# A change to a kernel

A Trainium2 kernel in raw Bass. Each change is traced through the code before it is run; then its result is given, and at the end why.

## The inputs

From the reference program:

~~~python
kernel_name = 'mk_gnn_preln_d1_gnn_r32_a978c8'
~~~

The reference program's inputs, by name, type and shape:

~~~text
x: float32 [3125, 64]
src: int32 [100000]
dst: int32 [100000]
edge_attr_64: float32 [100000, 64]
L0_gnn_enc_node_w: float32 [64, 64]
L0_gnn_enc_node_b: float32 [64]
L0_gnn_enc_edge_w: float32 [64, 64]
L0_gnn_enc_edge_b: float32 [64]
L0_gnn_ln_g: float32 [4, 64]
L0_gnn_ln_b: float32 [4, 64]
L0_gnn_mlp1_w: float32 [4, 64, 128]
L0_gnn_mlp1_b: float32 [4, 128]
L0_gnn_mlp_ln_g: float32 [4, 128]
L0_gnn_mlp_ln_b: float32 [4, 128]
L0_gnn_mlp2_w: float32 [4, 128, 64]
L0_gnn_mlp2_b: float32 [4, 64]
L0_gnn_t: float32 [4]
~~~

## The kernel

This version passes the check below. Parts that the changes do not touch are left out, as marked.

~~~python
import concourse.bass as bass
from concourse import mybir
from contextlib import ExitStack
F32 = mybir.dt.float32
BF16 = mybir.dt.bfloat16
I32 = mybir.dt.int32
U32 = mybir.dt.uint32
ALU = mybir.AluOpType
ACT = mybir.ActivationFunctionType
AX = mybir.AxisListType
N, H, E, L = 3125, 64, 100000, 4
H2 = 2 * H
MSG_EPS, DEN_EPS, LN_EPS = 1e-07, 1e-16, 1e-05
ROUND = 12582912.0
FAR = -1.0e30
P = 128
SUB = 4
CH = P * SUB
NCH = 98
HALF = NCH * CH
HALF_AT = E - HALF
# ... lines 22 to 24 left out
SW_SHIFT = HALF - HALF_AT
NP, NK = 125, 25
assert NP * NK == N
WIDTHS = (3, 4, 4, 4, 4, 4, 2)
GW = max(WIDTHS)
GROUPS = [(sum(WIDTHS[:j]), w) for j, w in enumerate(WIDTHS)]
assert sum(WIDTHS) == NK
NG = len(GROUPS)
ECOLS = E // NP
HB = 10
NHB = ECOLS // HB
assert NHB % 2 == 0 and NHB * HB == ECOLS and NHB <= NCH - 4
SB = 500
NSB = E // SB
assert NSB * SB == E
EMPTY_ROW = 2 * HALF
PRE = 2
RING = 7
USES = NCH // RING
# ... lines 44 to 50 stand in the diff
        ctx.enter_context(nc.allow_non_contiguous_dma(reason="columns of parameters"))
        def sb(name, shape, dt=F32):
            return ctx.enter_context(nc.sbuf_tensor(name, shape, dt))
        def pb(name, shape, dt=F32):
            return ctx.enter_context(nc.psum_tensor(name, shape, dt))
        def sem(name):
            return ctx.enter_context(nc.semaphore(name))
        z_rows = nc.dram_tensor("z_rows", (N, H), F32, kind="Internal").ap()
        sw_rows = nc.dram_tensor("sw_rows", (2 * HALF + 1, 2 * H), F32, kind="Internal").ap()
        max_cols = nc.dram_tensor("max_cols", (H, HALF), F32, kind="Internal").ap()
        e_cols = nc.dram_tensor("e_cols", (NCH, P, CH), F32, kind="Internal").ap()
        rank_of = nc.dram_tensor("rank_of", (E,), I32, kind="Internal").ap()
        src_sorted = nc.dram_tensor("src_sorted", (E, 1), I32, kind="Internal").ap()
        dst_sorted = nc.dram_tensor("dst_sorted", (E, 1), I32, kind="Internal").ap()
        attr_sorted = nc.dram_tensor("attr_sorted", (E, H), F32, kind="Internal").ap()
        ident = sb("ident", [P, P])
        chunk_sel = sb("chunk_sel", [NCH, NCH], BF16)
        below = sb("below", [NP, NP])
        edge_w2 = sb("edge_w2", [P, P])
        edge_b2 = sb("edge_b2", [P, 1])
        t_all = sb("t_all", [P, L])
        enc_wb = sb("enc_wb", [H + 1, H])
        w1b = sb("w1b", [H + 1, L, H2])
        w2_all = sb("w2_all", [H2, L, H])
# ... lines 75 to 81 stand in the diff
        w1_now = sb("w1_now", [H + 1, H2])
        w2_now = sb("w2_now", [H2, H])
        g1_now = sb("g1_now", [H2, 1])
        bb1_now = sb("bb1_now", [H2, 1])
        lng_now = sb("lng_now", [NP, H])
# ... lines 87 to 93 stand in the diff
        def two(name, shape, dt=F32):
            return [sb(f"{name}{s}", shape, dt) for s in range(2)]
        attr_in = two("attr_in", [P, SUB, 2, H])
        attr_t = sb("attr_t", [P, CH])
        e_in = [sb(f"e_in{b}", [P, CH]) for b in range(RING)]
        zsrc = [sb(f"zsrc{b}", [P, SUB, 2, H]) for b in range(RING)]
        r = two("r", [P, CH])
        u = two("u", [P, CH])
        decay = two("decay", [P, CH])
        M = two("M", [P, CH + 1])
        S = two("S", [P, CH])
        W = two("W", [P, CH])
        sw_out = two("sw_out", [P, 2, SUB, 2, H])
        seam_m = sb("seam_m", [H, 2])
        seam_x = sb("seam_x", [H, 1])
# ... lines 109 to 115 stand in the diff
        agg = two("agg", [NP, GW, H])
        rden = sb("rden", [NP, GW, H])
# ... lines 118 to 124 left out
        w1_mean = sb("w1_mean", [H + 1, L])
        w2_mean = sb("w2_mean", [H2, L])
        b2_mean = sb("b2_mean", [NP, L])
        eps_col = sb("eps_col", [P, 1])
# ... lines 129 to 135 left out
        count_i = sb("count_i", [NP, NP], I32)
        count_b = sb("count_b", [NP, NP], BF16)
# ... lines 138 to 140 left out
        hist_sum = sb("hist_sum", [NP, 1])
        cum = sb("cum", [NP, NK])
# ... lines 143 to 149 stand in the diff
        drop_flag = sb("drop_flag", [1, 1])
        unsorted_i = sb("unsorted_i", [1, 1], I32)
        node_i = sb("node_i", [NP, NK], I32)
        node_f = sb("node_f", [NP, NK])
        dst_all = sb("dst_all", [NP, SB], I32)
# ... lines 155 to 175 left out
        pA = pb("pA", [P, CH])
        pH = pb("pH", [P, CH])
        pX = [pb(f"pX{s}", [P, CH]) for s in range(2)]
        pR = [pb(f"pR{s}", [P, CH]) for s in range(2)]
        pT = [pb(f"pT{s}", [P, CH]) for s in range(2)]
# ... lines 181 to 183 left out
        consts = sem("consts")
        dve_consts = sem("dve_consts")
# ... lines 186 to 199 stand in the diff
        e_stored = [sem(f"e_stored{b}") for b in range(RING)]
        gathered = [sem(f"gathered{b}") for b in range(RING)]
        m_stored = [sem(f"m_stored{s}") for s in range(2)]
        sw_stored = [sem(f"sw_stored{s}") for s in range(2)]
# ... lines 204 to 217 left out
        s_done = sem("s_done")
        rex_done = sem("rex_done")
# ... lines 220 to 226 stand in the diff
        node_t_sb = sem("node_t_sb")
        y_mm = sem("y_mm")
# ... lines 229 to 232 left out
        o_mm = sem("o_mm")
        hres_done = sem("hres_done")
# ... lines 235 to 241 stand in the diff
        def value(engine, v):
            return v if isinstance(v, int) else engine.snap(v)
        def edge_rows(ap, h, first):
            return ap[bass.ds(first, CH), :].rearrange("(p t) c -> p t c", t=SUB)
        block = ctx.enter_context(nc.Block())
        @block.sync
        def _(sp):
            sp.dma_start(x_in[:, :, :], x.rearrange("(p k) c -> p k c", k=NK)).then_inc(x_loaded, 16)
            def load_windows(table, signal):
                for h in range(2):
                    first = h * HALF_AT
                    sp.dma_start(dst_win[:, h, 1:], table[first:first + HALF].rearrange("(q j) -> q j", j=CH)).then_inc(signal, 16)
                    tail = table[first:first + HALF - CH].rearrange("(q j) -> q j", j=CH)
                    sp.dma_start(dst_win[1:NCH, h, 0:1], tail[:, CH - 1:CH]).then_inc(signal, 16)
                sp.dma_start(seam_dst[:, :], table[HALF_AT - 1:HALF_AT + 1][None, :].to_broadcast([H, 2])).then_inc(signal, 16)
            def load_src(table, signal):
                for h in range(2):
                    sp.dma_start(src_win[:, h, :], table[h * HALF_AT:h * HALF_AT + HALF].rearrange("(q j) -> q j", j=CH)).then_inc(signal, 16)
# ... lines 260 to 264 left out
            with sp.If(unsorted != 0):
                sp.sem_inc(rank_stored, 16)
                for sweep in range(2):
                    with sp.Fori(0, NSB) as b:
                        turn = sp.snap(b + sweep * NSB)
                        sp.wait_ge(block_seen, turn + 1)
                        sp.sem_inc(sp_passed, 1)
                        sp.dma_start(dst_all[:, :], dst[bass.ds(b * SB, SB)][None, :].to_broadcast([NP, SB])).then_inc(block_in, 16)
                        if sweep:
                            sp.wait_ge(rank_ready, b + 1)
                            sp.sem_inc(sp_passed, 1)
                            sp.dma_start(rank_of[bass.ds(b * SB, SB)][None, :], rank_row[:, :]).then_inc(rank_stored, 16)
# ... lines 277 to 279 left out
                with sp.Fori(0, ECOLS) as c:
                    sp.wait_ge(move_free, c + 1)
                    sp.sem_inc(sp_passed, 1)
                    sp.dma_start(move_attr[:, :], attr.rearrange("(p c) h -> p c h", c=ECOLS)[:, bass.ds(c, 1), :].rearrange("p o h -> p (o h)")).then_inc(move_in, 16)
# ... lines 284 to 287 left out
            for s in range(2):
                sp.sem_inc(m_stored[s], 16)
                sp.sem_inc(sw_stored[s], 32)
            def load_attr(table, c):
                for h in range(2):
                    sp.dma_start(attr_in[c % 2][:, :, h, :], edge_rows(table, h, h * HALF_AT + c * CH)).then_inc(attr_loaded[c % 2], 16)
            def load_e(c):
                sp.dma_start(e_in[c % RING][:, :], e_cols[c, :, :]).then_inc(e_loaded[c % RING], 16)
            def store_m(g0, c):
                sp.wait_ge(m_done, done(g0 + c))
                sp.dma_start(max_cols[:, c * CH:(c + 1) * CH], M[c % 2][H:P, 1:CH + 1]).then_inc(m_stored[c % 2], 16)
            def store_sw(g0, c):
                sp.wait_ge(back_sb, 2 * g0 + 2 * (c + 1 + PRE))
                for h in range(2):
                    sp.dma_start(edge_rows(sw_rows, h, c * CH + h * HALF).rearrange("p t c -> p (t c)"),
                                 sw_out[c % 2][:, h, :, :, :].rearrange("p t s c -> p (t s c)")).then_inc(sw_stored[c % 2], 16)
            def first_layer(table):
# ... lines 305 to 315 left out
                        store_sw(0, c - 2)
                for c in range(AHEAD):
# ... lines 318 to 326 stand in the diff
                first_layer(attr)
            def next_layer(g0):
# ... lines 329 to 335 left out
            def end_layer(l, g0, seam_at):
# ... lines 337 to 339 left out
                if seam_at is None:
                    sp.wait_ge(seam_known, 1)
                    seam_at = sp.value_load(seam_end[0:1, 0:1], min_val=0, max_val=HALF - 1)
                q = value(sp, l * (NCH // 2))
                for s in range(2):
                    sp.wait_ge(sw_stored[s], q * 32 + 32 * (NCH // 2 + 1))
                    sp.wait_ge(m_stored[s], q * 16 + 16 * (NCH // 2 + 1))
                sp.sem_inc(sp_passed, 1)
# ... lines 348 to 370 stand in the diff
            pool.memset(below[:, :], 0.0).then_inc(consts, 1)
            pool.memset(chunk_sel[:, :], 0.0).then_inc(consts, 1)
            pool.wait_ge(consts, 3)
            pool.affine_select(out=ident[:, :], in_=ident[:, :], compare_op=ALU.not_equal, fill=1.0, base=0,
                               pattern=[[-1, P]], channel_multiplier=1).then_inc(consts, 1)
            pool.affine_select(out=below[:, :], in_=below[:, :], compare_op=ALU.is_ge, fill=1.0, base=0,
# ... lines 377 to 382 left out
            unsorted = pool.value_load(unsorted_i[0:1, 0:1], min_val=0, max_val=1)
            with pool.If(unsorted != 0):
                pool.sem_inc(move_free, 1)
                with pool.Fori(0, ECOLS) as c:
                    pool.wait_ge(move_in, c * 16 + 16)
                    pool.wait_ge(move_ready, c + 1)
                    pool.sem_inc(pool_passed, 1)
                    for table, rows in ((attr_sorted, move_attr), (src_sorted, move_src), (dst_sorted, move_dst)):
                        pool.indirect_dma_start(table, bass.IndirectOffsetOnAxis(move_rank[:, :].bitcast(U32), 0),
                                                rows[:, :], None).then_inc(moved, 16)
                    pool.wait_ge(moved, c * 48 + 48)
# ... lines 394 to 400 stand in the diff
                    if c >= RING or not first_layer:
                        pool.wait_ge(x_mm, done(g0 + (c - RING)))
                        pool.sem_inc(pool_passed, 1)
                    for h in range(2):
                        for t4 in range(SUB):
                            pool.indirect_dma_start(
                                zsrc[c % RING][:, t4, h, :], None, z_rows,
# ... lines 408 to 414 stand in the diff
                        pool.indirect_dma_start(
                            node_sw[:, k, :, :].rearrange("p s c -> p (s c)"), None, sw_rows,
                            bass.IndirectOffsetOnAxis(row_idx[:, k:k + 1].bitcast(U32), 0)).then_inc(node_in[j], 16)
            layer(0, first_layer=True)
            with pool.Fori(1, L) as l:
                layer(l)
        @block.scalar
        def _(act):
            for h in range(2):
                rows = slice(h * H, h * H + H)
                act.dma_start(edge_b2[rows, :], edge_b[:, None]).then_inc(par_in, 16)
            act.dma_start(t_all[:, :], t[None, :].to_broadcast([P, L])).then_inc(par_in, 16)
# ... lines 427 to 433 left out
            for all_, dram in ((lng_all, ln_g), (lnb_all, ln_b)):
                act.dma_start(all_[:, 0:L - 1, :], dram[None, 1:L, :].to_broadcast([NP, L - 1, H])).then_inc(par_in, 16)
                act.dma_start(all_[:, L - 1:L, :], dram[None, 0:1, :].to_broadcast([NP, 1, H])).then_inc(par_in, 16)
            act.dma_start(b2_all[:, :, :], b2[None, :, :].to_broadcast([NP, L, H])).then_inc(par_in, 16)
# ... lines 438 to 442 left out
            act.activation(scr2[:, :], scr[:, :], ACT.Sqrt, bias=eps_col[0:NP, :]).then_inc(enc_in, 1)
            for j, (k0, w) in enumerate(GROUPS):
# ... lines 445 to 447 left out
                act.activation(node_t[j % 2][0:H, 0:w * NP], (pA, pH)[j % 2][0:H, 0:w * NP], ACT.Copy).then_inc(enc_sb, 1)
            act.sem_inc(attr_sb, PRE)
            act.sem_inc(r_done, PRE)
            act.sem_inc(u_done, PRE)
            act.sem_inc(u_ps_done, PRE)
            act.sem_inc(decay_done, PRE)
            act.sem_inc(ex_done, PRE)
            act.sem_inc(back_sb, 2 * PRE)
            act.sem_inc(node_t_sb, PRE)
            act.sem_inc(sd1_done, PRE)
            act.sem_inc(hid_done, PRE)
            act.sem_inc(sd2_done, PRE)
            def layer(l, first_layer=False):
# ... lines 461 to 470 left out
                def messages(c):
# ... lines 472 to 474 left out
                    act.activation(r[s][:, :], pX[s][:, :], ACT.Relu).then_inc(r_done, 1)
# ... lines 476 to 483 left out
                def copy_out(c):
                    act.wait_ge(sw_stored[c % 2], q0 * 32 + (c // 2 + 1) * 32)
                    for b in range(2):
                        act.wait_ge(back_tp, 2 * g0 + 2 * c + (2 * PRE + b + 1))
                        act.activation(sw_out[c % 2][:, :, 2 * b:2 * b + 2, :, :].rearrange("p h t s c -> p (t s) h c"),
                                       pT[b][:, :].rearrange("p (a h c) -> p a h c", a=4, h=2), ACT.Copy).then_inc(back_sb, 1)
# ... lines 490 to 492 left out
                for c in range(NCH):
                    messages(c)
                    if first_layer and c + 1 < NCH:
# ... lines 496 to 498 left out
                    if first_layer and c + 1 < NCH:
                        edge_embedding(c + 1)
                    exps(c)
# ... lines 502 to 507 stand in the diff
                    act.wait_ge(y_mm, done(G0 + (j - 2)))
                    w = GROUPS[j][1]
                    act.activation(node_t[j % 2][0:H, 0:w * NP], (pA, pH)[j % 2][0:H, 0:w * NP], ACT.Copy).then_inc(node_t_sb, 1)
                def deviation1(j):
                    act.wait_ge(y_mm, done(G0 + j))
                    w = GROUPS[j][1]
# ... lines 514 to 517 left out
                    act.wait_ge(sum1_done, G0 + (j + 1))
                    act.activation(sd1[j % 2][:, 0:w], sum1[j % 2][:, 0:w], ACT.Sqrt, bias=eps_col[0:NP, :],
                                   scale=1.0 / H2).then_inc(sd1_done, 1)
                def deviation2(j):
                    act.wait_ge(hres_done, done(G0 + j))
                    k0, w = GROUPS[j]
                    for k in range(w):
                        last = act.activation(sq2[j % 2][:, k, :], hres[:, k0 + k, :], ACT.Square,
                                              accum_out=sum2[j % 2][:, k:k + 1])
                    last.then_inc(sum2_done, 1)
                    act.wait_ge(sum2_done, G0 + (j + 1))
                    act.activation(sd2[j % 2][:, 0:w], sum2[j % 2][:, 0:w], ACT.Sqrt, bias=eps_col[0:NP, :],
                                   scale=1.0 / H).then_inc(sd2_done, 1)
                def hidden(j):
                    act.wait_ge(hat_tp, done(G0 + j))
                    act.wait_ge(o_mm, done(G0 + (j - 2)))
# ... lines 534 to 539 stand in the diff
                for j in range(NG + 1):
                    if j < NG:
                        hidden(j)
                    if j + 1 < NG:
                        deviation1(j + 1)
                    if j + 2 < NG:
# ... lines 546 to 551 stand in the diff
        @block.tensor
        def _(pe):
# ... lines 554 to 556 left out
            for j, (k0, w) in enumerate(GROUPS):
# ... lines 558 to 564 left out
                if j >= 2:
                    pe.wait_ge(enc_out, j - 1)
# ... lines 567 to 570 left out
                if j == 0:
                    pe.wait_ge(order_step, 1)
                    pe.transpose(pT[0][0:1, 0:NCH], drop_col[:, :], ident[0:NCH, 0:NCH]).then_inc(order_tp, 1)
            pe.wait_ge(order_known, 1)
            unsorted = pe.value_load(unsorted_i[0:1, 0:1], min_val=0, max_val=1)
            with pe.If(unsorted != 0):
                pe.wait_ge(rank_base, 1)
                pe.matmul(pH[0:NP, 0:1], below[:, :], row_count[:, :], start=True, stop=True).then_inc(rank_base_mm, 1)
                with pe.Fori(0, NSB) as b:
                    pe.wait_ge(rank_summed, b + 1)
                    pe.matmul(pT[0][0:1, 0:SB], ones_col[:, :], rank_part[:, :], start=True, stop=True).then_inc(rank_mm, 1)
            pe.sem_inc(attr_tp, PRE)
            pe.sem_inc(x_mm, PRE)
            pe.sem_inc(back_tp, 2 * PRE)
            pe.sem_inc(node_tp, PRE)
            pe.sem_inc(y_mm, PRE)
            pe.sem_inc(hat_tp, PRE)
            pe.sem_inc(o_mm, PRE)
            pe.wait_ge(src_f_ready, 1)
            for h in range(2):
                for t4 in range(SUB):
                    last = pe.transpose(pR[h][:, t4 * NCH:(t4 + 1) * NCH], drops[:, h, t4:CH:SUB], ident[0:NCH, 0:NCH])
# ... lines 593 to 602 stand in the diff
                        pe.wait_ge(e_ready, c)
                    for t4 in range(SUB):
                        last = pe.transpose(pA[:, t4:CH:SUB], attr_in[c % 2][:, t4, :, :].rearrange("p h c -> p (h c)"), ident[:, :])
# ... lines 606 to 614 left out
                def add_edges(c):
                    if first_layer:
                        pe.wait_ge(e_ready, c + 1)
                    else:
                        pe.wait_ge(e_loaded[c % RING], value(pe, (l - 1) * (16 * USES)) + 16 * (c // RING + 1))
                    pe.wait_ge(sw_done, done(g0 + (c - 2)))
                    pe.matmul(pX[c % 2][:, :], ident[:, :], e_in[c % RING][:, :], start=True, stop=False, skip_group_check=True)
                def add_nodes(c):
                    pe.wait_ge(gathered[c % RING], value(pe, l * (128 * USES)) + 128 * (c // RING + 1))
# ... lines 624 to 627 left out
                def back(c):
                    pe.wait_ge(sw_done, done(g0 + c))
                    for b in range(2):
                        pe.wait_ge(back_sb, 2 * g0 + 2 * c + (2 * PRE + b - 1))
# ... lines 632 to 649 left out
                for c in range(NCH):
# ... lines 651 to 655 left out
                    if first_layer and c + 1 < NCH:
                        edge_linear(c + 1)
                    if first_layer and 0 <= c - 1 - HOT_AT < NHB:
                        count_nodes(c - 1 - HOT_AT)
                    if first_layer and c - 1 - HOT_AT == NHB:
                        pe.matmul(pH[0:NP, 0:NK], zeros_b[:, :], zeros_b[:, 0:NK], start=False, stop=True,
                                  **hist_mm).then_inc(hist_done, 1)
                    if first_layer and c - 1 - HOT_AT == NHB + 1:
                        pe.wait_ge(cum_step, 1)
# ... lines 665 to 675 stand in the diff
                    pe.wait_ge(agg_done, done(G0 + j))
                    pe.wait_ge(node_t_sb, done(G0 + (j - 2)))
                    pe.sem_inc(pe_passed, 1)
                    for k in range(w):
                        last = pe.transpose((pA, pH)[j % 2][0:H, k * NP:(k + 1) * NP], agg[j % 2][:, k, :], ident[0:NP, 0:NP])
                    last.then_inc(node_tp, 1)
                def linear1(j):
                    k0, w = GROUPS[j]
                    pe.wait_ge(node_t_sb, done(G0 + j))
                    pe.wait_ge(y_hat_done, done(G0 + (j - 2)))
                    for k in range(w):
                        last = pe.matmul(pX[j % 2][0:NP, k * H2:(k + 1) * H2], node_t[j % 2][:, k * NP:(k + 1) * NP],
                                         w1_now[:, :], start=True, stop=True)
                    last.then_inc(y_mm, 1)
# ... lines 690 to 698 stand in the diff
                    last.then_inc(hat_tp, 1)
                def linear2(j):
                    k0, w = GROUPS[j]
                    pe.wait_ge(hid_done, done(G0 + j))
                    pe.wait_ge(hres_done, done(G0 + (j - 2)))
# ... lines 704 to 710 left out
                for j in range(NG):
# ... lines 712 to 714 left out
                    if j + 2 < NG:
                        to_channels(j + 2)
                    linear2(j)
            layer(0, first_layer=True)
            with pe.Fori(1, L) as l:
                layer(l)
        @block.vector
        def _(dve):
            v = nc.vector
            v.memset(edge_w2[:, :], 0.0).then_inc(dve_consts, 1)
# ... lines 725 to 731 stand in the diff
            dve.wait_ge(x_loaded, 16)
            for k in range(NK):
                v.bn_stats(stats_all[:, k, :], x_in[:, k, :])
# ... lines 735 to 738 left out
            v.tensor_copy(scr[:, :], mv_all[:, :, 1]).then_inc(enc_in, 1)
            dve.wait_ge(enc_in, 2)
            v.reciprocal(scr2[:, :], scr2[:, :])
# ... lines 742 to 752 left out
            v.tensor_reduce(drop_col[:, :], drops[:, :, :], AX.XY, ALU.max).then_inc(order_step, 1)
            for j, (k0, w) in enumerate(GROUPS):
                dve.wait_ge(enc_mm, j + 1)
                last = v.tensor_copy(z[:, k0:k0 + w, :], pX[j % 2][0:NP, 0:w * H].rearrange("p (k c) -> p k c", c=H))
                last.then_inc(enc_out, 1)
                if j == 0:
                    dve.wait_ge(order_tp, 1)
                    v.tensor_reduce(drop_flag[:, :], pT[0][0:1, 0:NCH], AX.X, ALU.max)
# ... lines 761 to 767 stand in the diff
                v.memset(S[s][:, :], 0.0)
                v.memset(W[s][:, :], 0.0)
            dve.wait_ge(order_known, 1)
            unsorted = dve.value_load(unsorted_i[0:1, 0:1], min_val=0, max_val=1)
            with dve.If(unsorted != 0):
# ... lines 773 to 797 left out
                with dve.Fori(0, NSB) as b:
# ... lines 799 to 812 left out
                    dve.sem_inc(rank_summed, 1)
                    dve.wait_ge(rank_mm, b + 1)
                    dve.wait_ge(rank_stored, b * 16 + 16)
                    v.tensor_copy(rank_row[:, :], pT[0][0:1, 0:SB]).then_inc(rank_ready, 1)
# ... lines 817 to 833 left out
            v.tensor_scalar(fall_sb[:, :, :], dst_d[:, :, :], FAR, None, ALU.mult).then_inc(fall_ready, 1)
# ... lines 835 to 846 left out
            v.scalar_tensor_tensor(out=lo_b[:, :], in0=hi_f[:, :], scalar=-float(NK), in1=dst_f[:, :], op0=ALU.mult, op1=ALU.add)
            dve.drain()
            dve.wait_ge(par_in, 16 * N_PAR)
            for counter in (m_done, d_done, dm_done, um_done, s_done, rex_done, sw_done, agg_done, y_hat_done, hres_done):
                dve.sem_inc(counter, PRE)
            for mean, weight, n in ((w1_mean, w1b, H2), (w2_mean, w2_all, H), (b2_mean, b2_all, H)):
                v.tensor_reduce(mean[:, :], weight[:, :, :], AX.X, ALU.add)
                dve.drain()
                v.tensor_scalar(mean[:, :], mean[:, :], 1.0 / n, None, ALU.mult)
# ... lines 856 to 862 stand in the diff
                v.tensor_copy(w2_now[:, :], w2_all[:, one, :].rearrange("p o n -> p (o n)"))
                v.tensor_copy(g1_now[:, :], g1_all[:, one])
                v.tensor_copy(bb1_now[:, :], bb1_all[:, one])
                v.tensor_copy(lng_now[:, :], lng_all[:, one, :].rearrange("p o n -> p (o n)"))
                v.tensor_copy(lnb_now[:, :], lnb_all[:, one, :].rearrange("p o n -> p (o n)"))
                dve.drain().then_inc(layer_par, 1)
                v.tensor_tensor(hres[:, :, :], hres[:, :, :], b2_all[:, one, :].to_broadcast([NP, NK, H]), ALU.add)
                g0, q0 = value(dve, l * NCH), value(dve, l * (NCH // 2))
                def running_max(c):
# ... lines 872 to 875 left out
                    v.tensor_tensor_scan(M[s][:, 1:CH + 1], pR[s][:, :], u[s][:, :], M[s1][:, CH:CH + 1], ALU.add, ALU.max).then_inc(m_done, 1)
                    dve.wait_ge(m_done, done(g0 + c))
                    v.tensor_tensor(pR[s][:, :], pR[s][:, :], M[s][:, 0:CH], ALU.add).then_inc(d_done, 1)
                    dve.wait_ge(d_done, done(g0 + c))
                    v.tensor_tensor(pR[s][:, :], pR[s][:, :], M[s][:, 1:CH + 1], ALU.subtract).then_inc(dm_done, 1)
                    dve.wait_ge(u_ps_done, done(g0 + c))
                    v.tensor_tensor(pX[s][:, :], pX[s][:, :], M[s][:, 1:CH + 1], ALU.subtract).then_inc(um_done, 1)
                def running_sums(c):
# ... lines 884 to 887 left out
                    dve.wait_ge(back_tp, 2 * g0 + 2 * c + (2 * PRE - 2))
                    v.tensor_tensor_scan(S[s][:, :], decay[s][:, :], pX[s][:, :], S[s1][:, CH - 1:CH], ALU.mult, ALU.add).then_inc(s_done, 1)
                    dve.wait_ge(s_done, done(g0 + c))
                    v.tensor_tensor(pX[s][:, :], r[s][:, :], pX[s][:, :], ALU.mult).then_inc(rex_done, 1)
                    dve.wait_ge(rex_done, done(g0 + c))
                    v.tensor_tensor_scan(W[s][:, :], decay[s][:, :], pX[s][:, :], W[s1][:, CH - 1:CH], ALU.mult, ALU.add).then_inc(sw_done, 1)
                def node_one_hots(n):
# ... lines 895 to 899 left out
                    v.tensor_tensor(hot_lo[n % 2][:, :, :], count_b[:, None, 0:NK].to_broadcast([NP, HB, NK]),
                                    lo_b[:, cols][:, :, None].to_broadcast([NP, HB, NK]), ALU.is_equal).then_inc(hot_ready, 1)
                def node_ends_1():
# ... lines 903 to 905 left out
                    v.tensor_reduce(hist_sum[:, :], hist[:, :], AX.X, ALU.add).then_inc(cum_step, 1)
                    v.memset(scr[:, :], 0.0)
                    dve.drain()
                    v.tensor_tensor_scan(cum[:, :], hist[:, :], scr[:, :], 0.0, ALU.add, ALU.add)
                    v.tensor_scalar(has_edges[:, :], hist[:, :], 0.0, None, ALU.is_gt)
                def node_ends_2():
                    dve.wait_ge(cum_mm, 1)
                    dve.drain()
                    v.tensor_scalar(cum[:, :], cum[:, :], pH[0:NP, 64:65], None, ALU.add)
                    dve.drain()
                    v.tensor_scalar(scr[:, :], cum[:, :], float(HALF_AT), 1e9, ALU.is_le, ALU.mult)
                    dve.drain()
# ... lines 918 to 943 stand in the diff
                        node_one_hots(c - HOT_AT)
                    running_sums(c)
                    if first_layer and c - HOT_AT == NHB + 1:
                        node_ends_1()
                    if first_layer and c - HOT_AT == NHB + 2:
# ... lines 949 to 954 stand in the diff
                v.tensor_tensor(seam_m[:, 0:1], M[last_s][0:H, CUT_COL + 1:CUT_COL + 2], seam_fall[:, :], ALU.add)
# ... lines 956 to 958 left out
                v.tensor_scalar(seam_m[:, :], seam_m[:, :], seam_x[:, :], None, ALU.subtract).then_inc(seam_max, 1)
                dve.wait_ge(seam_exp, l + 1)
                v.tensor_scalar(seam_sw1[:, :], seam_sw1[:, :], seam_e[:, 1:2], None, ALU.mult)
                dve.drain()
# ... lines 963 to 969 stand in the diff
                    ks = slice(k0, k0 + w)
# ... lines 971 to 984 stand in the diff
                    dve.wait_ge(hat_tp, done(G0 + (j - 2)))
                    v.reciprocal(rs1[j % 2][:, 0:w], sd1[j % 2][:, 0:w])
                    dve.drain()
                    v.tensor_tensor(y_hat[j % 2][:, 0:w, :], pX[j % 2][0:NP, 0:w * H2].rearrange("p (k c) -> p k c", c=H2),
                                    rs1[j % 2][:, 0:w, None].to_broadcast([NP, w, H2]), ALU.mult).then_inc(y_hat_done, 1)
                def residual(j):
                    k0, w = GROUPS[j]
                    ks = slice(k0, k0 + w)
                    dve.wait_ge(o_mm, done(G0 + j))
                    v.tensor_tensor(hres[:, ks, :], pR[j % 2][0:NP, 0:w * H].rearrange("p (k c) -> p k c", c=H), hres[:, ks, :],
                                    ALU.add).then_inc(hres_done, 1)
                def norm2(j):
                    k0, w = GROUPS[j]
                    ks = slice(k0, k0 + w)
                    dve.wait_ge(sd2_done, done(G0 + j))
                    v.reciprocal(rs2[j % 2][:, 0:w], sd2[j % 2][:, 0:w])
                    dve.drain()
                    for k in range(w):
# ... lines 1003 to 1011 stand in the diff
                aggregate(2)
                for j in range(NG + 1):
                    if j >= 1:
                        residual(j - 1)
                    if j + 1 < NG:
                        norm1(j + 1)
                    if j >= 2:
                        norm2(j - 2)
# ... lines 1020 to 1030 stand in the diff
def kernel(**inputs):
    import numpy as _np
# ... lines 1033 to 1045 left out
~~~

## The check

Each version is built for the chip and then run in the instruction-level simulator with its race detector on. The run must end, and the outputs must be finite and agree with the reference within bounds. A version can fail by a data race, a semaphore race, a deadlock, NaN or inf, wrong values, a read of memory that it has not written, or a refusal by the build. The simulator fills memory that was never written with NaN and refuses most reads of bytes that still belong to an earlier tile.

## Change 1, to the kernel above

~~~diff
--- before.py
+++ after.py
@@ -44,7 +44,7 @@
 assert USES * RING == NCH
 AHEAD = RING - 1
 HOT_AT = 2
-assert HOT_AT + NHB + 4 < NCH
+assert HOT_AT + NHB + 5 < NCH
 def program(nc, x, src, dst, attr, enc_w, enc_b, edge_w, edge_b, ln_g, ln_b, w1, b1, g1, bb1, w2, b2, t, out):
     ctx = ExitStack()
     with ctx:
@@ -75,7 +75,7 @@
         g1_all = sb("g1_all", [H2, L])
         bb1_all = sb("bb1_all", [H2, L])
         b2_all = sb("b2_all", [NP, L, H])
-        zero_row = sb("zero_row", [1, 2 * H])
+        empty_row = sb("empty_row", [1, 2 * H])
         lng_all = sb("lng_all", [NP, L, H])
         lnb_all = sb("lnb_all", [NP, L, H])
         t_now = sb("t_now", [P, 1])
@@ -87,7 +87,7 @@
         lnb_now = sb("lnb_now", [NP, H])
         src_win = sb("src_win", [NCH, 2, CH], I32)
         idx_all = sb("idx_all", [P, 2, SUB, NCH], I32)
-        row_idx = sb("row_idx", [NP, NK], I32)
+        row_idx = sb("row_idx", [P, NK], I32)
         has_edges = sb("has_edges", [NP, NK])
         seam_end = sb("seam_end", [1, 1], I32)
         seam_fall = sb("seam_fall", [H, 1])
@@ -109,7 +109,14 @@
         seam_e = sb("seam_e", [H, 2])
         seam_sw1 = sb("seam_sw1", [H, 2])
         seam_sw = sb("seam_sw", [H, 2])
-        node_sw = sb("node_sw", [NP, NK, 2, H])
+        seam_agg = sb("seam_agg", [H, 3])
+        seam_add = sb("seam_add", [NP, H])
+        seam_hot = sb("seam_hot", [NP, NK])
+        seam_p = sb("seam_p", [NP, 1])
+        seam_kp = sb("seam_kp", [NP, 1])
+        seam_k = sb("seam_k", [1, 1], I32)
+        set_sqrt = sb("set_sqrt", [1, 1])
+        node_sw = sb("node_sw", [P, NK, 2, H])
         z = sb("z", [NP, NK, H])
         hres = sb("hres", [NP, NK, H])
         x_in = sb("x_in", [NP, NK, H])
@@ -143,7 +150,7 @@
         scr = sb("scr", [NP, NK])
         scr2 = sb("scr2", [NP, NK])
         seam_col = sb("seam_col", [NP, 1])
-        seam_row = sb("seam_row", [1, 4])
+        seam_f = sb("seam_f", [NP, 1])
         seam_dst = sb("seam_dst", [H, 2], I32)
         drops = sb("drops", [NCH, 2, CH])
         drop_col = sb("drop_col", [NCH, 1])
@@ -186,14 +193,14 @@
         fall_ready, zero_stored = sem("fall_ready"), sem("zero_stored")
         src_in, src_f_ready, idx_tp, idx_ready = (sem(n) for n in ("src_in", "src_f_ready", "idx_tp", "idx_ready"))
         hot_ready, hot_used, hist_done, cum_step, cum_mm = (sem(n) for n in ("hot_ready", "hot_used", "hist_done", "cum_step", "cum_mm"))
-        seam_known = sem("seam_known")
+        seam_known, seam_k_known, rows_known = sem("seam_known"), sem("seam_k_known"), sem("rows_known")
         order_step, order_tp, order_known = sem("order_step"), sem("order_tp"), sem("order_known")
         block_in, block_seen, rank_summed, rank_mm, rank_ready, rank_stored, rank_base, rank_base_mm = (
             sem(n) for n in ("block_in", "block_seen", "rank_summed", "rank_mm", "rank_ready", "rank_stored", "rank_base", "rank_base_mm"))
         cols_in, move_in, move_ready, moved, move_free, resorted_in = (
             sem(n) for n in ("cols_in", "move_in", "move_ready", "moved", "move_free", "resorted_in"))
         enc_in, enc_tp, enc_sb, enc_mm, enc_out = (sem(n) for n in ("enc_in", "enc_tp", "enc_sb", "enc_mm", "enc_out"))
-        z_ready, z_stored = sem("z_ready"), sem("z_stored")
+        z_linear, z_ready, z_stored = sem("z_linear"), sem("z_ready"), sem("z_stored")
         layer_par = sem("layer_par")
         attr_loaded = [sem(f"attr_loaded{s}") for s in range(2)]
         e_loaded = [sem(f"e_loaded{b}") for b in range(RING)]
@@ -220,7 +227,7 @@
         sw_done = sem("sw_done")
         back_tp = sem("back_tp")
         back_sb = sem("back_sb")
-        seam_in, seam_max, seam_exp, seam_done, seam_stored = (sem(n) for n in ("seam_in", "seam_max", "seam_exp", "seam_done", "seam_stored"))
+        seam_in, seam_max, seam_exp, seam_mean, seam_tp = (sem(n) for n in ("seam_in", "seam_max", "seam_exp", "seam_mean", "seam_tp"))
         node_in = [sem(f"node_in{j}") for j in range(NG)]
         agg_done = sem("agg_done")
         node_tp = sem("node_tp")
@@ -235,7 +242,7 @@
         sd2_done = sem("sd2_done")
         sum1_done, sum2_done = sem("sum1_done"), sem("sum2_done")
         out_ready, out_stored = sem("out_ready"), sem("out_stored")
-        sp_passed, pool_passed, pe_passed = (sem(f"{n}_passed") for n in ("sp", "pool", "pe"))
+        sp_passed, pool_passed, pe_passed, act_passed = (sem(f"{n}_passed") for n in ("sp", "pool", "pe", "act"))
         N_PAR = 2 + 9 + 4 + 2
         def done(turn):
             return turn + (1 + PRE)
@@ -318,9 +325,13 @@
                     sp.wait_ge(e_stored[c], 16 * USES)
                     sp.wait_ge(x_mm, done(NCH - RING + c))
                     load_e(c)
-            sp.wait_ge(z_ready, 1)
-            sp.dma_start(z_rows.rearrange("(p k) c -> p k c", k=NK), z[:, :, :]).then_inc(z_stored, 16)
-            sp.dma_start(sw_rows[EMPTY_ROW:EMPTY_ROW + 1, :], zero_row[:, :]).then_inc(zero_stored, 16)
+            def store_z(j):
+                k0, w = GROUPS[j]
+                sp.dma_start(z_rows.rearrange("(p k) c -> p k c", k=NK)[:, k0:k0 + w, :], z[:, k0:k0 + w, :]).then_inc(z_stored, 16)
+            for j in range(NG):
+                sp.wait_ge(enc_out, j + 1)
+                store_z(j)
+            sp.dma_start(sw_rows[EMPTY_ROW:EMPTY_ROW + 1, :], empty_row[:, :]).then_inc(zero_stored, 16)
             with sp.If(unsorted != 0):
                 first_layer(attr_sorted)
             with sp.Else():
@@ -348,23 +359,24 @@
                 sp.dma_start(seam_m[:, 1:2], max_cols[:, bass.ds(seam_at, 1)]).then_inc(seam_in, 16)
                 seam_row_ap = sw_rows[bass.ds(seam_at + HALF, 1), :].rearrange("o (s c) -> c (o s)", s=2)
                 sp.dma_start(seam_sw1[:, :], seam_row_ap).then_inc(seam_in, 16)
-                sp.wait_ge(seam_done, l + 1)
-                sp.dma_start(sw_rows[bass.ds(seam_at + HALF, 1), :].rearrange("o (s c) -> c (o s)", s=2),
-                             seam_sw[:, :]).then_inc(seam_stored, 16)
-                sp.wait_ge(z_ready, l + 2)
-                sp.dma_start(z_rows.rearrange("(p k) c -> p k c", k=NK), z[:, :, :]).then_inc(z_stored, 16)
+                zg = value(sp, l * NG)
+                for j in range(NG):
+                    sp.wait_ge(z_ready, zg + (j + 1))
+                    sp.sem_inc(sp_passed, 1)
+                    store_z(j)
                 return seam_at
             seam_at = end_layer(0, 0, None)
             with sp.Fori(1, L) as l:
                 g0 = value(sp, l * NCH)
                 next_layer(g0)
                 end_layer(l, g0, seam_at)
-            sp.wait_ge(z_stored, 16 * (L + 1))
-            sp.wait_ge(out_ready, 1)
-            sp.dma_start(out.rearrange("(p k) c -> p k c", k=NK), x_in[:, :, :]).then_inc(out_stored, 16)
+            for j, (k0, w) in enumerate(GROUPS):
+                sp.wait_ge(out_ready, j + 1)
+                sp.dma_start(out.rearrange("(p k) c -> p k c", k=NK)[:, k0:k0 + w, :], x_in[:, k0:k0 + w, :]).then_inc(out_stored, 16)
+            sp.wait_ge(z_stored, 16 * NG * (L + 1))
             for b in range(RING):
                 sp.wait_ge(e_loaded[b], 16 * ((L - 1) * USES + (1 if b < AHEAD else 0)))
-            sp.wait_ge(out_stored, 16)
+            sp.wait_ge(out_stored, 16 * NG)
         @block.gpsimd
         def _(pool):
             pool.memset(ident[:, :], 0.0).then_inc(consts, 1)
@@ -394,7 +406,7 @@
                     pool.sem_inc(move_free, 1)
             pool.wait_ge(idx_ready, 2)
             def layer(l, first_layer=False):
-                pool.wait_ge(z_stored, l * 16 + 16)
+                pool.wait_ge(z_stored, l * (16 * NG) + 16 * NG)
                 pool.sem_inc(pool_passed, 1)
                 g0 = value(pool, l * NCH)
                 for c in range(NCH):
@@ -408,7 +420,9 @@
                                 bass.IndirectOffsetOnAxis(idx_all[:, h, t4, c:c + 1].bitcast(U32), 0)).then_inc(gathered[c % RING], 16)
                 if first_layer:
                     pool.wait_ge(zero_stored, 16)
-                pool.wait_ge(seam_stored, l * 16 + 16)
+                    pool.wait_ge(rows_known, 1)
+                for s in range(2):
+                    pool.wait_ge(sw_stored[s], l * (16 * NCH) + 16 * (NCH + 2))
                 pool.sem_inc(pool_passed, 1)
                 for j, (k0, w) in enumerate(GROUPS):
                     for k in range(k0, k0 + w):
@@ -502,6 +516,7 @@
                 copy_out(NCH - 1)
                 act.wait_ge(seam_max, l + 1)
                 act.activation(seam_e[:, :], seam_m[:, :], ACT.Exp).then_inc(seam_exp, 1)
+                act.activation(set_sqrt[:, :], eps_col[0:1, :], ACT.Sqrt)
                 G0 = value(act, l * NG)
                 def to_sb(j):
                     act.wait_ge(node_tp, done(G0 + j))
@@ -534,6 +549,11 @@
                     w = GROUPS[j][1]
                     act.activation(hid_t[j % 2][:, 0:w * NP], pT[j % 2][:, 0:w * NP], ACT.Relu,
                                    bias=bb1_now[:, :], scale=g1_now[:, :]).then_inc(hid_done, 1)
+                def relu_z(j):
+                    act.wait_ge(z_linear, G0 + (j + 1))
+                    act.sem_inc(act_passed, 1)
+                    k0, w = GROUPS[j]
+                    act.activation(z[:, k0:k0 + w, :], z[:, k0:k0 + w, :], ACT.Relu).then_inc(z_ready, 1)
                 to_sb(0)
                 deviation1(0)
                 to_sb(1)
@@ -546,6 +566,9 @@
                         to_sb(j + 2)
                     if j >= 1:
                         deviation2(j - 1)
+                    if j >= 2:
+                        relu_z(j - 2)
+                relu_z(NG - 1)
             layer(0, first_layer=True)
             with act.Fori(1, L) as l:
                 layer(l)
@@ -593,10 +616,13 @@
                 last.then_inc(idx_tp, 1)
             def layer(l, first_layer=False):
                 g0 = value(pe, l * NCH)
-                pe.wait_ge(z_ready, l + 1)
                 if first_layer:
+                    pe.wait_ge(enc_out, NG)
                     pe.wait_ge(fall_ready, 1)
                     pe.wait_ge(idx_ready, 2)
+                else:
+                    pe.wait_ge(z_ready, l * NG)
+                    pe.sem_inc(pe_passed, 1)
                 def attr_to_channels(c):
                     pe.wait_ge(attr_loaded[c % 2], 32 * (c // 2 + 1))
                     if c >= 1:
@@ -665,11 +691,19 @@
                         pe.matmul(pH[0:NP, 64:65], below[:, :], hist_sum[:, :], start=True, stop=True).then_inc(cum_mm, 1)
                     if first_layer and c - 1 - HOT_AT == NHB + 2:
                         pe.wait_ge(cum_step, 2)
-                        pe.transpose(pH[0:1, 128:128 + NP], seam_col[:, :], ident[0:NP, 0:NP]).then_inc(cum_mm, 1)
+                        pe.matmul(pH[0:NP, 128:128 + NP], seam_col[:, 0:1].to_broadcast([NP, NP]), ident[0:NP, 0:NP],
+                                  start=True, stop=True).then_inc(cum_mm, 1)
+                    if first_layer and c - 1 - HOT_AT == NHB + 3:
+                        pe.wait_ge(cum_step, 3)
+                        pe.transpose(pH[0:1, 256:256 + NP], seam_kp[:, :], ident[0:NP, 0:NP]).then_inc(cum_mm, 1)
                     if c + 1 < NCH:
                         falls(c + 1)
                         add_edges(c + 1)
                 back(NCH - 1)
+                pe.wait_ge(seam_mean, l + 1)
+                pe.wait_ge(back_sb, 2 * g0 + 2 * (NCH + PRE))
+                pe.sem_inc(pe_passed, 1)
+                pe.matmul(pT[0][0:NP, 0:H], seam_agg[:, 2:3].to_broadcast([H, NP]), ident[0:H, 0:H], start=True, stop=True).then_inc(seam_tp, 1)
                 G0 = value(pe, l * NG)
                 def to_channels(j):
                     k0, w = GROUPS[j]
@@ -690,9 +724,7 @@
                 def hat_to_channels(j):
                     k0, w = GROUPS[j]
                     pe.wait_ge(y_hat_done, done(G0 + j))
-                    if j < 2:
-                        pe.wait_ge(back_sb, 2 * g0 + 2 * (NCH + PRE))
-                    else:
+                    if j >= 2:
                         pe.wait_ge(hid_done, done(G0 + (j - 2)))
                     for k in range(w):
                         last = pe.transpose(pT[j % 2][:, k * NP:(k + 1) * NP], y_hat[j % 2][:, k, :], ident[0:NP, 0:NP])
@@ -725,7 +757,9 @@
             v.memset(eps_col[:, :], LN_EPS).then_inc(dve_consts, 1)
             dve.wait_ge(consts, 8)
             v.tensor_copy(count_b[:, :], count_i[:, :])
-            v.memset(zero_row[:, :], 0.0)
+            v.memset(empty_row[:, 0:H], 1.0)
+            v.memset(empty_row[:, H:2 * H], -MSG_EPS)
+            v.memset(row_idx[:, :], EMPTY_ROW)
             v.memset(zeros_b[:, :], 0.0).then_inc(dve_consts, 1)
             for s in range(2):
                 v.memset(node_t[s][H:H + 1, :], 1.0).then_inc(dve_consts, 1)
@@ -761,7 +795,6 @@
                     dve.drain()
                     v.tensor_copy(unsorted_i[:, :], drop_flag[:, :]).then_inc(order_known, 1)
             dve.wait_ge(enc_out, NG)
-            dve.sem_inc(z_ready, 1)
             v.memset(hres[:, :, :], 0.0)
             for s in range(2):
                 v.memset(M[s][:, :], 0.0)
@@ -856,7 +889,8 @@
                 dve.drain()
                 v.tensor_tensor(weight[:, :, :], weight[:, :, :], mean[:, :, None].to_broadcast(list(weight.shape)), ALU.subtract)
             dve.drain()
-            def layer(l, first_layer=False):
+            def layer(l, seam_k_at=None):
+                first_layer = seam_k_at is None
                 one = bass.ds(l, 1)
                 v.tensor_copy(t_now[:, :], t_all[:, one])
                 v.tensor_copy(w1_now[:, :], w1b[:, one, :].rearrange("p o n -> p (o n)"))
@@ -918,26 +952,36 @@
                     v.tensor_tensor(scr[:, :], scr[:, :], cum[:, :], ALU.add)
                     dve.drain()
                     v.tensor_reduce(seam_col[:, :], scr[:, :], AX.X, ALU.min).then_inc(cum_step, 1)
-                    v.tensor_scalar(scr2[:, :], cum[:, :], -1.0, 0.0, ALU.add, ALU.max)
-                    dve.drain()
-                    v.tensor_scalar(scr[:, :], scr2[:, :], float(HALF_AT), float(SW_SHIFT), ALU.is_ge, ALU.mult)
-                    dve.drain()
-                    v.tensor_tensor(scr[:, :], scr[:, :], scr2[:, :], ALU.add)
-                    dve.drain()
-                    v.tensor_scalar(scr[:, :], scr[:, :], -float(EMPTY_ROW), None, ALU.add)
-                    dve.drain()
-                    v.tensor_tensor(scr[:, :], scr[:, :], has_edges[:, :], ALU.mult)
-                    dve.drain()
-                    v.tensor_scalar(scr[:, :], scr[:, :], float(EMPTY_ROW), None, ALU.add)
-                    dve.drain()
-                    v.tensor_copy(row_idx[:, :], scr[:, :])
                 def node_ends_3():
                     dve.wait_ge(cum_mm, 2)
-                    v.tensor_reduce(seam_row[:, 0:1], pH[0:1, 128:128 + NP], AX.X, ALU.min)
-                    dve.drain()
-                    v.tensor_scalar(seam_row[:, 1:2], seam_row[:, 0:1], -float(1 + HALF_AT), None, ALU.add)
-                    dve.drain()
-                    v.tensor_copy(seam_end[:, :], seam_row[:, 1:2]).then_inc(seam_known, 1)
+                    v.tensor_reduce(seam_f[:, :], pH[0:NP, 128:128 + NP], AX.X, ALU.min)
+                    dve.drain()
+                    v.tensor_scalar(seam_end[:, :], seam_f[0:1, :], -float(1 + HALF_AT), None, ALU.add).then_inc(seam_known, 1)
+                    v.tensor_scalar(seam_hot[:, :], cum[:, :], seam_f[:, 0:1], None, ALU.is_equal)
+                    dve.drain()
+                    v.tensor_tensor(seam_hot[:, :], seam_hot[:, :], has_edges[:, :], ALU.mult)
+                    dve.drain()
+                    v.tensor_reduce(seam_p[:, :], seam_hot[:, :], AX.X, ALU.max)
+                    v.tensor_tensor(has_edges[:, :], has_edges[:, :], seam_hot[:, :], ALU.subtract)
+                    v.tensor_tensor(seam_hot[:, :], seam_hot[:, :], count_b[:, 0:NK], ALU.mult)
+                    dve.drain()
+                    v.tensor_reduce(seam_kp[:, :], seam_hot[:, :], AX.X, ALU.max).then_inc(cum_step, 1)
+                    v.tensor_scalar(scr2[:, :], cum[:, :], -1.0, 0.0, ALU.add, ALU.max)
+                    dve.drain()
+                    v.tensor_scalar(scr[:, :], scr2[:, :], float(HALF_AT), float(SW_SHIFT), ALU.is_ge, ALU.mult)
+                    dve.drain()
+                    v.tensor_tensor(scr[:, :], scr[:, :], scr2[:, :], ALU.add)
+                    dve.drain()
+                    v.tensor_scalar(scr[:, :], scr[:, :], -float(EMPTY_ROW), None, ALU.add)
+                    dve.drain()
+                    v.tensor_tensor(scr[:, :], scr[:, :], has_edges[:, :], ALU.mult)
+                    dve.drain()
+                    v.tensor_scalar(scr[:, :], scr[:, :], float(EMPTY_ROW), None, ALU.add)
+                    dve.drain()
+                    v.tensor_copy(row_idx[0:NP, :], scr[:, :]).then_inc(rows_known, 1)
+                def node_ends_4():
+                    dve.wait_ge(cum_mm, 3)
+                    v.tensor_reduce(seam_k[:, :], pH[0:1, 256:256 + NP], AX.X, ALU.max).then_inc(seam_k_known, 1)
                 for c in range(NCH):
                     running_max(c)
                     if first_layer and 0 <= c - HOT_AT < NHB:
@@ -949,6 +993,11 @@
                         node_ends_2()
                     if first_layer and c - HOT_AT == NHB + 3:
                         node_ends_3()
+                    if first_layer and c - HOT_AT == NHB + 4:
+                        node_ends_4()
+                if seam_k_at is None:
+                    dve.wait_ge(seam_k_known, 1)
+                    seam_k_at = dve.value_load(seam_k[0:1, 0:1], min_val=0, max_val=NK - 1)
                 last_s = (NCH - 1) % 2
                 dve.wait_ge(sw_done, g0 + (NCH + PRE))
                 dve.wait_ge(seam_in, l * 32 + 32)
@@ -963,7 +1012,19 @@
                 for n, scanned in enumerate((S, W)):
                     v.scalar_tensor_tensor(out=seam_sw[:, n:n + 1], in0=scanned[last_s][0:H, CUT_COL:CUT_COL + 1],
                                            scalar=seam_e[:, 0:1], in1=seam_sw1[:, n:n + 1], op0=ALU.mult, op1=ALU.add)
-                dve.drain().then_inc(seam_done, 1)
+                dve.drain()
+                v.tensor_scalar(seam_agg[:, 0:1], seam_sw[:, 0:1], DEN_EPS, None, ALU.add)
+                v.scalar_tensor_tensor(out=seam_agg[:, 1:2], in0=seam_sw[:, 0:1], scalar=MSG_EPS, in1=seam_sw[:, 1:2], op0=ALU.mult, op1=ALU.add)
+                dve.drain()
+                v.reciprocal(seam_agg[:, 0:1], seam_agg[:, 0:1])
+                dve.drain()
+                v.tensor_tensor(seam_agg[:, 2:3], seam_agg[:, 0:1], seam_agg[:, 1:2], ALU.mult).then_inc(seam_mean, 1)
+                dve.wait_ge(seam_tp, l + 1)
+                v.tensor_scalar(seam_add[:, :], pT[0][0:NP, 0:H], seam_p[:, 0:1], None, ALU.mult)
+                dve.drain()
+                z_seam = z[:, bass.ds(seam_k_at, 1), :].rearrange("p o c -> p (o c)")
+                v.tensor_tensor(z_seam, z_seam, seam_add[:, :], ALU.add)
+                dve.drain()
                 G0 = value(dve, l * NG)
                 def aggregate(j):
                     k0, w = GROUPS[j]
@@ -971,14 +1032,11 @@
                     dve.wait_ge(node_in[j], l * (16 * w) + 16 * w)
                     dve.wait_ge(node_tp, done(G0 + (j - 2)))
                     a = agg[j % 2][:, 0:w, :]
-                    v.tensor_scalar(rden[:, 0:w, :], node_sw[:, ks, 0, :], DEN_EPS, None, ALU.add)
-                    v.scalar_tensor_tensor(out=a, in0=node_sw[:, ks, 0, :], scalar=MSG_EPS, in1=node_sw[:, ks, 1, :], op0=ALU.mult, op1=ALU.add)
-                    dve.drain()
-                    v.reciprocal(rden[:, 0:w, :], rden[:, 0:w, :])
-                    dve.drain()
-                    v.tensor_tensor(a, a, rden[:, 0:w, :], ALU.mult)
-                    dve.drain()
-                    v.tensor_tensor(a, a, z[:, ks, :], ALU.add).then_inc(agg_done, 1)
+                    v.reciprocal(rden[:, 0:w, :], node_sw[0:NP, ks, 0, :])
+                    dve.drain()
+                    v.tensor_tensor(a, node_sw[0:NP, ks, 1, :], rden[:, 0:w, :], ALU.mult)
+                    dve.drain()
+                    v.scalar_tensor_tensor(out=a, in0=a, scalar=MSG_EPS, in1=z[:, ks, :], op0=ALU.add, op1=ALU.add).then_inc(agg_done, 1)
                 def norm1(j):
                     w = GROUPS[j][1]
                     dve.wait_ge(sd1_done, done(G0 + j))
@@ -1003,9 +1061,7 @@
                         v.scalar_tensor_tensor(out=z[:, k0 + k, :], in0=hres[:, k0 + k, :], scalar=rs2[j % 2][:, k:k + 1],
                                                in1=lng_now[:, :], op0=ALU.mult, op1=ALU.mult)
                     dve.drain()
-                    v.tensor_tensor(z[:, ks, :], z[:, ks, :], lnb_now[:, None, :].to_broadcast([NP, w, H]), ALU.add)
-                    dve.drain()
-                    v.tensor_scalar_max(z[:, ks, :], z[:, ks, :], 0.0)
+                    v.tensor_tensor(z[:, ks, :], z[:, ks, :], lnb_now[:, None, :].to_broadcast([NP, w, H]), ALU.add).then_inc(z_linear, 1)
                 aggregate(0)
                 aggregate(1)
                 norm1(0)
@@ -1020,11 +1076,14 @@
                     if j + 3 < NG:
                         aggregate(j + 3)
                 norm2(NG - 1)
-                dve.drain().then_inc(z_ready, 1)
-            layer(0, first_layer=True)
+                return seam_k_at
+            seam_k_at = layer(0)
             with dve.Fori(1, L) as l:
-                layer(l)
-            v.tensor_tensor(x_in[:, :, :], x_in[:, :, :], z[:, :, :], ALU.add).then_inc(out_ready, 1)
+                layer(l, seam_k_at)
+            for j, (k0, w) in enumerate(GROUPS):
+                ks = slice(k0, k0 + w)
+                dve.wait_ge(z_ready, NG * (L - 1) + j + 1)
+                v.tensor_tensor(x_in[:, ks, :], x_in[:, ks, :], z[:, ks, :], ALU.add).then_inc(out_ready, 1)
 _INS = ['x', 'src', 'dst', 'edge_attr_64', 'L0_gnn_enc_node_w', 'L0_gnn_enc_node_b', 'L0_gnn_enc_edge_w', 'L0_gnn_enc_edge_b',
         'L0_gnn_ln_g', 'L0_gnn_ln_b', 'L0_gnn_mlp1_w', 'L0_gnn_mlp1_b', 'L0_gnn_mlp_ln_g', 'L0_gnn_mlp_ln_b',
         'L0_gnn_mlp2_w', 'L0_gnn_mlp2_b', 'L0_gnn_t']
~~~

### Trace

1. Hunks in order.
- The assert grows to `NHB + 5`.
- `zero_row` becomes `empty_row`. `row_idx` and `node_sw` grow to P partitions. New small seam tiles, `set_sqrt`, `seam_f`.
- Semaphores: `seam_k_known`, `rows_known`, `z_linear`, `seam_mean`, `seam_tp`, `act_passed` added; `seam_done`, `seam_stored` removed.
- SP: `z` and `out` are stored per group; the seam store to `sw_rows` goes.
- Pool: `z_stored` counts scale by NG; node gathers wait on `rows_known` and `sw_stored`.
- ACT: a dummy Sqrt into `set_sqrt`; `relu_z` takes over the ReLU of `z`.
- PE: new layer-entry waits; a matmul into `pH[:,128:253]`, a transpose into `pH[0:1,256:381]`, a seam matmul into `pT[0]`; the `back_sb` wait leaves `hat_to_channels`.
- DVE: new memsets, `node_ends_3` rewritten, `node_ends_4`, a seam add into `z`, a shorter `aggregate`, `z_linear`, per-group output add.

2. Constants. ECOLS = 100000/125 = 800, NHB = 80, and 2+80+5 = 87 < 98 holds. HALF = 50176, HALF_AT = 49824, NG = 7. SBUF growth per partition is about 400 B.

3. `z_ready`. The old initial increment is gone; `relu_z` runs for j = 0..5 in the loop (loop j = 2..7) and once for 6, giving 7 per layer. SP waits `zg + (j + 1)`: 1..7 in layer 0, 22..28 in layer 3. PE waits `l * NG`: 7, 14, 21. The final DVE waits are 21+j+1 = 22..28. `z_linear`: `norm2(j - 2)` gives 0..5, `norm2(NG - 1)` gives 6; 7 per layer against `G0 + (j + 1)`. All counts are reached.

4. `z_stored`. Seven stores at the start (112), seven per layer; total 7·16·5 = 560 = `16 * NG * (L + 1)`. Pool waits 112·(l+1), always a full total. Can a later store fill the count early? Stores of layer l need `z_ready`, which follows `node_in`, which follows Pool's wait in that layer. The wait has one meaning.

5. `sw_stored` on Pool. Initial 32, plus 49 chunks × 32 per layer per slot: after layer l, 32 + 1568(l+1). Pool's `l * (16 * NCH) + 16 * (NCH + 2)` = 1568l + 1600, the same number. Does the next layer overwrite `sw_rows` or bump the count under the gathers? Its stores follow PE's layer entry (`z_ready` ≥ 7(l+1)), which follows every `aggregate`, each waiting `node_in[j]`. That chain covers it.

6. Gather shape. `node_sw[:, k, :, :]` and `row_idx[:, k:k + 1]` both now span 128 partitions. Partitions 125..127 of `row_idx` come from `v.memset(row_idx[:, :], EMPTY_ROW)`, so they fetch row 100352 of a table of 100353 rows, stored under `zero_stored`. `rows_known` orders the later copy before the gathers.

7. `empty_row` and the removed `sp.wait_ge(z_ready, 1)`. The memsets precede, on DVE, the copies that raise `enc_out`, with `wait_ge(x_loaded)` and drains between; SP waits `enc_out` up to 7 before the store. The Trainium skill (PSUM — Partial Sum Buffer) states the VectorE queue is strict FIFO, and `dve.drain()` in group 0 precedes `enc_out` 2.

8. Deadlock among `norm2`, `relu_z`, `deviation2`? ACT at loop j runs `deviation2(j - 1)` (needs `residual(j - 1)`, DVE loop j), then `relu_z(j - 2)` (needs `norm2(j - 2)`, DVE loop j, which needs `deviation2(j - 2)`, ACT loop j−1). DVE loop j also runs `norm1(j + 1)` before `norm2`, needing `deviation1(j + 1)`, issued by ACT earlier in loop j. No cycle forms. The `cum_step`/`cum_mm` chain: DVE c=84 `node_ends_2` (step 2), PE c=85 matmul (mm 2), DVE c=85 `node_ends_3` (step 3), PE c=86 transpose (mm 3), DVE c=86 `node_ends_4`; the same stagger as the earlier links.

9. `pH` bank. The matmul at columns 128..252 follows `cum_step` 2, after DVE's read of `pH[:,64:65]`. The transpose at 256..380 follows `cum_step` 3, raised after drains that follow the read of 128..252. `start=True` clears bits of finished groups only. `to_channels(1)` later writes `pH` after `agg_done`.

10. `pT[0]` seam matmul. It waits `back_sb` ≥ 2g0+200, the total after the last `copy_out` (4 + 196 at l=0), so ACT's reads are done; this wait also replaces the one removed from `hat_to_channels` for both banks, PE being in order. DVE reads after `seam_tp`. `hat_to_channels(0)` rewrites `pT[0]` only after `y_hat_done`, raised by DVE after that read and the drains that follow it. Can `seam_mean` stall? DVE needs `seam_in`, which needs `sw_stored`, which needs `back(NCH - 1)`, issued by PE before the wait.

11. Operands. `seam_col[:, 0:1].to_broadcast([NP, NP])` is the stationary operand, K=125, M=125, step 0 along the free dim; out[m,n] = seam_col[n], so each partition's min is the global min. The seam matmul gives out[m,n] = seam_agg[n,2], shape 125×64. The Trainium skill does not say whether a zero step is refused for a stationary operand; partitions come from dim 0 with a normal step, as the SBUF — State Buffer page requires. `seam_end` and `seam_k` are I32 outputs of whole numbers below 2^24. All two-input DVE operands start at partition 0.

12. Seam add into `z`. Is the store of `z` to `z_rows` finished? DVE has waited `sw_done` of all chunks, downstream of `gathered`, downstream of Pool's `z_stored` wait. Are the previous layer's ACT ReLU writes finished? PE's `z_ready` wait heads the same chain. `norm2` overwrites `z` after `aggregate` of that group: `aggregate(j + 3)` runs well ahead of `norm2(j + 3)`, with drains between.

13. Arithmetic. Normal node: old (eps·S+W)/(S+1e-16)+z, new W/S+eps+z; with S ≥ 1 at a segment end these agree. Empty node: S=1, W=−eps gives −eps+eps+z = z, finite. Seam node: `seam_hot` marks cum = seam value with edges, one node, since nodes with edges have distinct cum. It leaves `has_edges`, fetches the empty row, and gets z + seam aggregate from the add, masked by `seam_p`. `count_b[:, 0:NK]` is used as the column index in `node_one_hots`, so `seam_kp` holds k; its iota is left out. In `node_ends_3`, `seam_p` and `has_edges` read `seam_hot` before the overwrite with no drain between: a write after read on one FIFO engine.

14. `set_sqrt`. ACT writes it once per layer, with no semaphore on the instruction and no reader. Is the write in layer l+1 ordered after that of layer l? Between them ACT issues many activations and waits on its own later counters (`act.wait_ge(sum1_done, ...)` after an increment on a later instruction), on a FIFO queue. Its input `eps_col` is read already by the first Sqrt. `relu_z` is in place, one instruction. Next layer's `hres` update against ACT's `deviation2` reads: `norm2(6)` waited `sd2_done`; the dropped drain guarded only `z`, now covered by `z_ready`. The `lng_now`/`lnb_now` copies follow `norm2`'s reads in DVE order without the old trailing drain; a same-engine write after read.

15. Output. Each group's add waits `z_ready`, SP stores on `out_ready`, and 7×16 = 112 is awaited. The adds only read `z`, beside the last `store_z`.

16. Weighing. Counts match, no cycle appears, values agree. The riskiest new access is the seam matmul into `pT[0]` with a zero-step stationary operand; its ordering is closed by `pe.wait_ge(back_sb, 2 * g0 + 2 * (NCH + PRE))`. Remaining possibilities are a refusal of that operand or a race report at the dropped layer-end drain. The forecast is a pass.

Verdict before the run: it passes the check (chance of passing: 70 in 100).

### Result

The version failed with a data race.

~~~text
RaceCondition: Single-core race (core 0)
WRITE(lnb_now) without proper synchronization with prior op READ(lnb_now) which is DVE instruction #1200, but this WRITE is only synchronized with DVE instructions through #1199.
Prior Instruction I-23480 : DVE TensorTensor out=[dt.float32@z_set+1472:[[1600, 125], [1, 128]]] in=[dt.float32@z_set+1472:[[1600, 125], [1, 128]], dt.float32@lnb_now_set:[[64, 125], [0, 2], [1, 64]]] op=AluOpType.add  update:S[z_linear]++1
Current Instruction I-23514 : DVE TensorCopy out=[dt.float32@lnb_now_set:[[64, 125], [1, 64]]] in=[dt.float32@lnb_all_set:R[DVE_tmp_23515][[256, 125], [1, 64]]] 
~~~

## Trying a fix

The message pairs a read and a write of `lnb_now` on DVE. The earlier instruction, I-23480, is the last `norm2` add: offset 1472 is 23 * 64 and its width is 2, so it is group 6, with `z_linear` attached. It is DVE instruction #1200. The later one, I-23514, is the next layer's copy into `lnb_now`, ordered only through #1199. Step 14 saw this pair and took engine order as enough. Change 1 removed `dve.drain().then_inc(z_ready, 1)` after `norm2(NG - 1)`, and no wait on `z_linear` stands on DVE before the copies. The repair must complete that add first; a plain drain at layer end does so without the obsolete increment. `node_ends_3` has the same form: two readers of `seam_hot` precede its overwrite without a drain, so one goes there too.

~~~diff
--- before.py
+++ after.py
@@ -964,4 +964,5 @@
                     v.tensor_reduce(seam_p[:, :], seam_hot[:, :], AX.X, ALU.max)
                     v.tensor_tensor(has_edges[:, :], has_edges[:, :], seam_hot[:, :], ALU.subtract)
+                    dve.drain()
                     v.tensor_tensor(seam_hot[:, :], seam_hot[:, :], count_b[:, 0:NK], ALU.mult)
                     dve.drain()
@@ -1077,4 +1078,5 @@
                         aggregate(j + 3)
                 norm2(NG - 1)
+                dve.drain()
                 return seam_k_at
             seam_k_at = layer(0)
~~~

The layer-end drain completes the group 6 add before any `lnb_now` copy, and the second drain separates both `seam_hot` readers from its overwrite. Neither changes a semaphore count or waits on another engine, so no deadlock or space problem is added. The main risk is a fault first visible in later layers, such as the cross-layer order of `z`, `set_sqrt` or `sw_rows`, or a wrong value. Those chains appear closed, so a pass is likely. Chance of passing: 85 in 100.

The patched version passed the check.

The run confirms that ordering the last add before the next layer's copies closes the race; it was not run on a chip. The layer-end drain cures the fault and keeps the change, giving up any overlap of that add with those copies. The failing run reported only the later layer-end race, so the need of the `seam_hot` drain is unproven.

## Why change 1 failed

The rule comes from the message: program order on DVE did not order this write after the read. Two drains used to lie between them, the one after the add in `norm2` and the layer-end one. The change removed both, and the last drain left precedes the add.

Harm on a chip is not settled. The Trainium skill (VectorE: DVE Perf Modes) measures stale data for a same-engine read after write; this pair is a write after read. Six copies, `t_now` to `lng_now`, are issued between the two instructions, so harm looks unlikely.

The trace in hindsight. Step 14 dismissed the pair because it took the FIFO queue as completion order. Step 16 listed a race report at the dropped drain as possible but ranked it below a pass.

"The dropped drain guarded only `z`" is false: it also stood between the read of `lnb_now` and the next layer's copy. Listing the operands read after the last remaining `dve.drain()` in `norm2` shows `lnb_now`, with no drain or DVE wait before its rewrite. The step also left out the removed drain before `tensor_scalar_max`.

`lng_now`, named beside it, differs: its reads are followed by the drain that remains.

Step 13 took the undrained `seam_hot` overwrite as safe on the same ground. It comes earlier on DVE than the reported pair, yet the failing run did not report it, and the printed output does not say why. The patched version drains it.

To carry over. When a change removes a `dve.drain()`, list every tile read or written after the last remaining drain before it, not only the tile its semaphore signalled. Up to the next drain or wait that covers them, check each read against later writes on the same engine, and each write against later reads and writes, into the next layer or trip as well.
